# A change to a kernel

A Trainium2 kernel in raw Bass. Each change is traced through the code before it is run; then its result is given, and at the end why.

## The inputs

From the reference program:

~~~python
kernel_name = 'mk_adaln_d1_jaxref_r8_e971c3'
~~~

The reference program's inputs, by name, type and shape:

~~~text
L0_attn_x: float32 [1, 2048, 256]
L0_attn_w_qa: float32 [256, 96]
L0_attn_q_a_norm_w: float32 [96]
L0_attn_w_qb: float32 [96, 3072]
L0_attn_w_kva: float32 [256, 128]
L0_attn_kv_a_norm_w: float32 [64]
L0_attn_w_kvb: float32 [64, 4096]
L0_attn_w_o: float32 [2048, 256]
L0_ffn_w_gate: float32 [256, 8]
L0_ffn_wi_0: float32 [8, 256, 128]
L0_ffn_wi_1: float32 [8, 256, 128]
L0_ffn_wo: float32 [8, 128, 256]
L0_c: float32 [1, 256]
L0_wmod: float32 [256, 1536]
~~~

## The kernel

This version passes the check below. Parts that the changes do not touch are left out, as marked.

~~~python
import math
from contextlib import ExitStack
import numpy as np
import concourse.bass as bass
import concourse.mybir as mybir
F32 = mybir.dt.float32
F32R = mybir.dt.float32r
BF16 = mybir.dt.bfloat16
F16 = mybir.dt.float16
U32 = mybir.dt.uint32
ACT = mybir.ActivationFunctionType
ALU = mybir.AluOpType
AXX = mybir.AxisListType.X
P = 128
S, D = 2048, 256
H, QL, KVL = 16, 96, 64
DN, DR, DV = 128, 64, 128
E, M = 8, 128
NT = S // P
NP = H // 2
KD = D // P
BT = 4
NB = NT // BT
BW = BT * P
SCALE = 1.0 / math.sqrt(DN + DR)
LN_EPS, RMS_EPS = 1e-5, 1e-6
# ... lines 27 to 32 left out
FIRST = []
# ... lines 34 to 37 left out
NC = len(CHUNKS)
FIRST.append(NC)
S_RING, P_RING, PT_RING, MX_RING = 5, 8, 5, 8
# ... lines 41 to 65 left out
    turn, at = divmod(s - FIRST[1], NC)
# ... lines 67 to 81 left out
def adaln_block_kernel(nc, x, w_qa, q_norm, w_qb, w_kva, kv_norm, w_kvb, w_o, w_gate, wi_0, wi_1, wo, c, wmod,
                       cos_t, sin_t, cos_k, sin_k, out):
    stack = ExitStack()
    def sb(scope, name, shape, dt=F32):
        return scope.enter_context(nc.sbuf_tensor(name, shape, dt))
    def sem(name):
        return stack.enter_context(nc.semaphore(name))
    with stack:
        bank = [stack.enter_context(nc.psum_tensor(f"bank{n}", [P, BW], F32)) for n in range(8)]
        lat = sb(stack, "lat", [P, NT, H * KVL])
        w_vo = sb(stack, "w_vo", [P, NP, D])
        rowsum = sb(stack, "rowsum", [P, NT, H + 2, 4])
        ident = sb(stack, "ident", [P, P])
        gates = sb(stack, "gates", [P, 2, D])
        modc = sb(stack, "modc", [P, 4, KD])
        neg_half = sb(stack, "neg_half", [P, 2 * BT])
        turnstile = sb(stack, "turnstile", [P, 1])
# ... lines 99 to 110 left out
        wq_dram = nc.dram_tensor("wq_parts", (2, NP + 1, QL, 3 * P), F32, kind="Internal").ap()
# ... lines 112 to 115 left out
def prepare(nc, sb, sem, k):
    bank, lat, ident, modc, gates, neg_half = k["bank"], k["lat"], k["ident"], k["modc"], k["gates"], k["neg_half"]
    turnstile = k["turnstile"]
    w_vo, wq_dram, values, ident16, mask16 = k["w_vo"], k["wq_dram"], k["values"], k["ident16"], k["mask16"]
    kt = [(k["kt_a_hi"], k["kt_a_lo"]), (k["kt_b_hi"], k["kt_b_lo"]), (k["ql_hi"], k["ql_lo"])]
    with ExitStack() as own:
        flat = lat[:, :, :].rearrange("p t n -> p (t n)")
# ... lines 123 to 130 left out
        xs = sb(own, "xs", [P, NT, D])
# ... lines 132 to 142 left out
        stats = sb(own, "stats", [P, BT, 6])
        mv = sb(own, "mv", [P, BT, 2])
        rstd = sb(own, "rstd", [P, BT])
# ... lines 146 to 151 left out
        xn = xn_place[:, 0:BT * D].rearrange("p (t n) -> p t n", t=BT)
        qn = xn_place[:, BT * D:BT * (D + QL)].rearrange("p (t n) -> p t n", t=BT)
        ht = ht_place.rearrange("p (k n) -> p k n", k=KD)
# ... lines 155 to 178 left out
        for at, hd in ((KVL, 0), (P, 1)):
            moves += [(at, 0, even[:, :, hd], 1.0), (at, 1, odd[:, :, hd], 1.0)]
        for at, hd in ((2 * P, 1), (2 * P + DR, 0)):
# ... lines 182 to 190 left out
        with nc.Block() as block:
# ... lines 192 to 359 left out
            def _(pe):
# ... lines 361 to 388 left out
                for g in range(2):
                    for j in range(8):
                        last = pe.matmul(bank[g][0:QL, j * KVL:j * KVL + KVL], wqb_t[:, 8 * g + j, :], wk_t[:, 8 * g + j, :],
# ... lines 392 to 394 left out
                for n in range(NP // 2):
                    for j in range(4):
                        h = 4 * n + j
                        last = pe.matmul(bank[2 + n][(h % 2) * KVL:(h % 2) * KVL + KVL, (j // 2) * D:(j // 2) * D + D],
# ... lines 399 to 403 left out
                with pe.Fori(0, NB) as b:
                    pe.wait_ge(xn_ok, b * BT + BT)
                    for kd in range(KD):
                        for t in range(BT):
                            last = pe.transpose(bank[kd][:, t * P:t * P + P], xn[:, t, kd * P:kd * P + P], ident[:, :])
                        last.then_inc(xt_mm, 1)
                    pe.wait_ge(ht_ok, b * KD + KD)
                    for t in range(BT):
                        for kd in range(KD):
                            last = pe.matmul(bank[2 + t][:, 0:QL + KVL + DR], ht[:, kd, t * P:t * P + P], wa[:, kd, :],
# ... lines 414 to 416 left out
                    for n, at in enumerate((0, KVL)):
                        for t in range(BT):
                            last = pe.transpose(bank[6 + n][:, t * P:t * P + P], kk[:, t, at:at + P], ident[:, :])
                        last.then_inc(kk_mm, 1)
                    for t in range(BT):
                        last = pe.transpose(bank[0][0:QL, t * P:t * P + P], qn[:, t, :], ident[:, :])
                    last.then_inc(kk_mm, 1)
def attend(nc, sb, sem, k):
    bank, lat, rowsum, ident, wq_dram, values = k["bank"], k["lat"], k["rowsum"], k["ident"], k["wq_dram"], k["values"]
# ... lines 426 to 430 left out
    with ExitStack() as own:
        wq = [sb(own, f"wq_pair_{p}", [QL, 3 * P], F32R) for p in ("hi", "lo")]
# ... lines 433 to 465 left out
        def query_products(pe, g, part, use):
            w = [wq[p][:, part * P:part * P + P] for p in range(2)]
            x = [ql[p][:, g].rearrange("p t n -> p (t n)") for p in range(2)]
            for n, (a, b) in enumerate(((0, 0), (0, 1), (1, 0))):
                last = pe.matmul(bank_of(use)[:, :], w[a], x[b], start=(n == 0), stop=(n == 2))
            last.then_inc(use_done, 1)
        ROT, PLAIN = (slice(DR, P), slice(0, DR)), (slice(0, DR), slice(DR, P))
        def query_cosine(dve, g, part, use):
            at = slice(g * BW, g * BW + BW)
# ... lines 475 to 482 left out
        def query_sum(dve, hd):
            dve.tensor_tensor(out=qf[ROT[hd], hd, :], in0=qf[ROT[hd], hd, :], in1=qs[ROT[hd], :], op=ALU.add).then_inc(q_sum, 1)
        def query_high(act, g, hd, n):
            act.wait_ge(q_sum, n * 2 + (hd + 1))
            act.activation(q_hi[:, g % 2, hd, :], qf[:, hd, :], ACT.Copy).then_inc(q_hi_ok, 1)
        def query_low(pool, g, hd, n):
            pool.wait_ge(q_hi_ok, n * 2 + (hd + 1))
            pool.tensor_tensor(out=q_lo[:, g % 2, hd, :], in0=qf[:, hd, :], in1=q_hi[:, g % 2, hd, :].bitcast(F32),
                               op=ALU.subtract).then_inc(q_lo_ok, 1)
        with nc.Block() as block:
            @block.sync
            def _(sp):
                for part in range(2):
                    sp.dma_start(wq[part][:, :].bitcast(F32), wq_dram[part, 0]).then_inc(wq_in, 16)
                with sp.Fori(0, NP) as hp:
                    sp.wait_ge(use_done, hp * NU + (BASE_USES + USE["q", NG - 2, 2] + 1))
                    for part in range(2):
                        sp.dma_start(wq[part][:, :].bitcast(F32),
                                     wq_dram[part, bass.ds(hp + 1, 1)].rearrange("g p n -> (g p) n")).then_inc(wq_in, 16)
                sp.wait_ge(wq_in, 32 * (NP + 1))
            @block.gpsimd
            def _(pool):
                pool.memset(rowsum[:, :, :, :], 0.0).then_inc(zeroed, 1)
                for hd in range(2):
                    query_low(pool, 0, hd, 0)
                def low_parts(hp, s):
# ... lines 509 to 511 left out
                    pool.tensor_tensor(out=pt_lo[:, s % PT_RING, 0:n], in0=full, in1=cut(full),
                                       op=ALU.subtract).then_inc(low_ok["p"], 1)
# ... lines 514 to 516 left out
                with pool.Fori(0, NP) as hp:
# ... lines 518 to 525 left out
            def _(act):
                act.sem_inc(exp_done, CREDIT)
                act.sem_inc(bank_read["a"], CREDIT)
# ... lines 529 to 534 left out
                def exponentials(hp, s):
# ... lines 536 to 541 left out
                    act.activation(probs[:, s % P_RING, 0:n * P], s_bank[s % S_RING][:, 0:n * P], ACT.Exp,
                                   bias=shift[:, item % MX_RING:item % MX_RING + 1],
                                   accum_out=rowsum[:, i, h, c:c + 1] if hp is None else
                                   rowsum[:, i, bass.ds(hp * 2 + (2 * ahead + h), 1), c]).then_inc(exp_done, 1)
                def evacuate(hp, s):
# ... lines 547 to 549 left out
                    act.activation(pt[:, s % PT_RING, 0:n * P], bank_of(u)[:, 0:n * P], ACT.Copy).then_inc(bank_read["a"], 1)
# ... lines 551 to 563 left out
                with act.Fori(0, NP) as hp:
# ... lines 565 to 576 left out
            def _(dve):
                dve.sem_inc(bank_read["v"], CREDIT)
                dve.sem_inc(sum_read, 1)
# ... lines 580 to 586 left out
                def maximum(hp, item):
                    slot, chunks = item % MX_RING, chunks_of(item)
                    for s in chunks:
# ... lines 590 to 592 left out
                        if len(chunks) > 1:
                            dve.tensor_reduce(out=mx[:, slot, c:c + 1], in_=of, axis=AXX, op=ALU.max).then_inc(chunk_max, 1)
                        else:
                            dve.tensor_reduce(out=nmx[:, slot:slot + 1], in_=of, axis=AXX, op=ALU.max,
                                              negate=True).then_inc(row_max, 1)
                    if len(chunks) > 1:
                        ahead, s = divmod(chunks[-1], NC)
                        dve.wait_ge(chunk_max, count((ahead * len(MANY) + MANY.index(s) + 1), hp, len(MANY)))
                        dve.tensor_reduce(out=nmx[:, slot:slot + 1], in_=mx[:, slot, 0:len(chunks)], axis=AXX, op=ALU.max,
                                          negate=True).then_inc(row_max, 1)
                    dve.wait_ge(row_max, count(item + 1, hp, NI))
                    dve.tensor_scalar(shift[:, slot:slot + 1], nmx[:, slot:slot + 1], P_SHIFT, None, ALU.add).then_inc(max_ok, 1)
                def move(hp, item):
                    for s in chunks_of(item):
# ... lines 607 to 612 left out
                        if low_on_vector(s):
                            wait_read(dve, hp, u)
                            dve.tensor_tensor(out=pt_lo[:, s % PT_RING, 0:n * P], in0=full, in1=cut(full),
                                              op=ALU.subtract).then_inc(low_ok["v"], 1)
# ... lines 617 to 620 left out
                with dve.Fori(0, NP) as hp:
                    for r in ROUNDS:
# ... lines 623 to 631 left out
                        dve.tensor_reduce(out=lat[:, i, bass.ds(hp * (2 * KVL) + h * KVL, KVL)],
                                          in_=o_bank[:, 0:2 * KVL].rearrange("p (a n) -> p n a", a=2), axis=AXX,
                                          op=ALU.add).then_inc(sum_read, 1)
# ... lines 635 to 640 left out
            def _(pe):
                pe.sem_inc(use_done, CREDIT)
                pe.sem_inc(pv_done, CREDIT)
# ... lines 644 to 651 left out
                def scores(hp, item):
# ... lines 653 to 658 left out
                    for s in chunks_of(item):
                        _, c, n = CHUNKS[s % NC]
                        to = s_bank[s % S_RING]
                        cols = max(n * P, 2 * P)
                        at = slice(c * BW, c * BW + cols)
                        keys = [kt_hi[h][:, at], kt_lo[h][:, at]]
                        diagonal = s == chunks_of(item)[-1]
                        pe.wait_ge(exp_done, count(CREDIT + s - S_RING + 1, hp, NC))
                        for m, (a, b) in enumerate(((0, 0), (0, 1), (1, 0))):
                            last = pe.matmul(to[:, 0:cols], q[a], keys[b], start=(m == 0), stop=(m == 2 and not diagonal))
                        if diagonal:
                            last = pe.matmul(to[:, (n - 1) * P:n * P], ident16[:, :], mask16[:, :], start=False, stop=True)
                        last.then_inc(sc_done, 1)
                def transpose(hp, s):
                    u, n = use_of(s), CHUNKS[s % NC][2]
                    pe.wait_ge(exp_done, count(CREDIT + s + 1, hp, NC))
                    if not (hp is None and s < 2):
                        wait_read(pe, hp, u - 2)
                    for j in range(n):
                        last = pe.transpose(bank_of(u)[:, j * P:j * P + P], probs[:, s % P_RING, j * P:j * P + P], ident[:, :])
                    last.then_inc(use_done, 1)
                def weigh(hp, s):
                    item, c, n = CHUNKS[s]
                    e = "v" if low_on_vector(s) else "p"
                    pe.wait_ge(low_ok[e], hp * LOWS[e] + lows(e, s + 1))
                    if s == FIRST[item]:
                        pe.wait_ge(sum_read, hp * NI + (item + 1))
                    for j in range(n):
                        key = 4 * c + j
                        high = cut(pt[:, s % PT_RING, j * P:j * P + P])
                        end = s == FIRST[item + 1] - 1 and j == n - 1
                        pe.matmul(o_bank[:, 0:2 * KVL], high, values[:, key, :], start=(c == 0 and j == 0), stop=False)
                        last = pe.matmul(o_bank[:, 0:KVL], pt_lo[:, s % PT_RING, j * P:j * P + P], values[:, key, 0:KVL],
                                         start=False, stop=end)
                    last.then_inc(pv_done, 1)
# ... lines 694 to 697 left out
                with pe.Fori(0, NP) as hp:
                    for r in ROUNDS:
                        scores(hp, r)
                        new, old = chunks_of(r - 1), chunks_of(r - 2)
                        while new or old:
                            for s in new[:2]:
                                transpose(hp, s)
                            for s in old[:2]:
                                weigh(hp, s)
                            new, old = new[2:], old[2:]
                        for c, part in prep_parts(r):
                            if c == NG - 1 and part == 0:
                                pe.wait_ge(wq_in, hp * 32 + 64)
                            use = USE["q", c, part]
                            wait_read(pe, hp, use - 2)
                            query_products(pe, (c + 1) % NG, part, use)
def cut(a):
# ... lines 715 to 736 stand in the diff
        top = sb(own, "top", [P, BT, 8])
        top_at = sb(own, "top_at", [P, BT, 8], U32)
        top_f = sb(own, "top_f", [P, BT, 2])
        gap = sb(own, "gap", [P, BT])
        ratio = sb(own, "ratio", [P, BT])
# ... lines 742 to 929 stand in the diff
    inv = (np.float32(1.0) / np.float32(10000.0) ** (np.arange(0, DR, 2, dtype=np.float32) / np.float32(DR))).astype(np.float32)
    freqs = np.outer(np.arange(S, dtype=np.float32), inv).astype(np.float32)
    emb = np.concatenate((freqs, freqs), -1)
    return np.cos(emb).astype(np.float32), np.sin(emb).astype(np.float32)
def kernel(**inputs):
    import concourse.bacc as bacc
    from concourse.bass_utils import run_bass_kernel_spmd
    nc = bacc.Bacc("TRN2", target_bir_lowering=False, num_devices=1)
    cos, sin = rotary_tables()
    signs = np.where(np.arange(DR) % 2 == 0, np.float32(-1), np.float32(1))
# ... lines 940 to 944 left out
    out = nc.dram_tensor("out_0", (1, S, D), F32, kind="ExternalOutput").ap()
# ... lines 946 to 948 left out
~~~

## The check

Each version is built for the chip and then run in the instruction-level simulator with its race detector on. The run must end, and the outputs must be finite and agree with the reference within bounds. A version can fail by a data race, a semaphore race, a deadlock, NaN or inf, wrong values, a read of memory that it has not written, or a refusal by the build. The simulator fills memory that was never written with NaN and refuses most reads of bytes that still belong to an earlier tile. The race detector takes semaphore waits and drains, with what follows from them, as order. Queue order serves between TensorE's matmuls and transposes, except in the row-tile case below; on another engine it does not order a compute instruction's write after an earlier compute instruction's read, whatever the distance. It also counts as data races, when nothing orders them, two engines on one PSUM bank and 32-partition quadrant, reads included; two matmuls from different row tiles of one tiling mode into one bank and quadrant; and two Pool instructions in which different Q7 cores both read or both write the same 16 partitions, the cores being counted from each operand's start partition. A wait on an engine's compute instruction covers its earlier compute instructions. Most reads of SBUF or PSUM bytes last written under another tensor's name are refused, padding included.

## Change 1, to the kernel above

~~~diff
--- before.py
+++ after.py
@@ -715,22 +715,35 @@
     return a.bitcast(BF16).rearrange("p (n e) -> p n e", e=2)[:, :, 1]
 def experts(nc, sb, sem, k):
     bank, lat, rowsum, ident, gates = k["bank"], k["lat"], k["rowsum"], k["ident"], k["gates"]
-    modc, neg_half, w_vo, turnstile = k["modc"], k["neg_half"], k["w_vo"], k["turnstile"]
+    modc, neg_half, turnstile = k["modc"], k["neg_half"], k["turnstile"]
+    up_bank = ((bank[0], bank[1]), (bank[6], bank[7]))
+    down_bank, front_bank = bank[2:4], bank[4:6]
     with ExitStack() as own:
         xs = sb(own, "xs_again", [P, NT, D])
-        wi = [sb(own, f"wi_{n}", [P, KD, E, M]) for n in range(2)]
-        wo = sb(own, "wo_sb", [P, E, D])
+        w_vo = k["w_vo"]
+        wvo_hi = sb(own, "wvo_hi", [P, NP, D], F32R)
+        wvo_lo = sb(own, "wvo_lo", [P, NP, D], F32R)
+        wi_hi = [sb(own, f"wi_{n}_hi", [P, KD, E, M], F32R) for n in range(2)]
+        wi_lo = [sb(own, f"wi_{n}_lo", [P, KD, E, M], F32R) for n in range(2)]
+        wo_hi = sb(own, "wo_hi", [P, E, D], F32R)
+        wo_lo = sb(own, "wo_lo", [P, E, D], F32R)
+        wo = w_vo
         wg = sb(own, "wg", [P, KD, E])
-        den = sb(own, "den", [P, BT, H])
-        rden = sb(own, "rden", [P, BT, H])
+        rden = sb(own, "rden", [P, NT, H])
         lat_n = sb(own, "lat_n", [P, 2, H, KVL])
-        lat_t = sb(own, "lat_t", [P, 2, NP, P])
-        y = sb(own, "y", [P, BT, D])
+        lat_hi = sb(own, "lat_hi", [P, NP, P], F32R)
+        lat_lo = sb(own, "lat_lo", [P, NP, P], F32R)
         stats = sb(own, "stats2", [P, BT, 6])
         mv = sb(own, "mv2", [P, BT, 2])
         rstd = sb(own, "rstd2", [P, BT])
         xn = sb(own, "xn2", [P, BT, D])
         ht = sb(own, "ht2", [P, KD, BW])
+        ht_hi = sb(own, "ht2_hi", [P, KD, BW], F32R)
+        ht_lo = sb(own, "ht2_lo", [P, KD, BW], F32R)
+        silu = sb(own, "expert_silu", [P, 2, BW])
+        stage = [xn[:, :, :].rearrange("p t (a m) -> p (t a) m", m=M), ht[:, :, :].rearrange("p k (a m) -> p (k a) m", m=M),
+                 silu[:, :, :].rearrange("p k (a m) -> p (k a) m", m=M)]
+        pieces = [(n, kd) for n in range(2) for kd in range(KD)]
         places = sb(own, "places", [P, E], mybir.dt.int32)
         placesf = sb(own, "placesf", [P, E])
         logits = sb(own, "logits", [P, BT, E])
@@ -742,188 +755,357 @@
         total = sb(own, "total", [P, BT])
         first_w = sb(own, "first_w", [P, BT])
         second_w = sb(own, "second_w", [P, BT])
+        route1 = sb(own, "route1", [P, BT, E])
+        route2 = sb(own, "route2", [P, BT, E])
         route = sb(own, "route", [P, BT, E])
-        route2 = sb(own, "route2", [P, BT, E])
-        silu = sb(own, "silu", [P, 2, BW])
-        inner = sb(own, "inner", [P, 2, BW])
-        names = ("x2_in wi_in wo_in wg_in place_i place_f wo_ok den_ok rden_ok latn_ok latt_mm latt_ok att_mm y_ok st2_ok mv2_ok "
-                 "var2_ok rstd2_ok xn2_ok xt2_mm ht2_ok lg_mm lg_ok top_ok at_ok gap_ok ratio_ok tot_ok w1_ok w2_ok topf_ok "
-                 "route_a route_ok up_mm silu_ok inner_ok down_mm down_read out_ok").split()
-        q = {n: sem(n) for n in names}
+        inner = silu
+        inner_hi = sb(own, "inner_hi", [P, 2, BW], F32R)
+        inner_lo = sb(own, "inner_lo", [P, 2, BW], F32R)
+        dma = {n: sem(n) for n in "x2_in wo_in wg_in out_ok".split()}
+        wi_in = [sem(f"wi_in_{i}") for i in range(len(pieces))]
+        place_i, place_f = sem("place_i"), sem("place_f")
+        whole_ok, w_hi, w_lo = sem("whole_ok"), sem("w_hi"), sem("w_lo")
+        den_ok, rden_ok, latn_ok = sem("den_ok"), sem("rden_ok"), sem("latn_ok")
+        flipped = sem("flipped")
+        lath_ok, latl_ok = sem("lath_ok"), sem("latl_ok")
+        att_mm, y_ok = sem("att_mm"), sem("y_ok")
+        st2_ok, mv2_ok, var2_ok, rstd2_ok, xn2_ok = (sem(n) for n in ("st2_ok", "mv2_ok", "var2_ok", "rstd2_ok", "xn2_ok"))
+        xt2_mm, ht2_ok, hth_ok, htl_ok = sem("xt2_mm"), sem("ht2_ok"), sem("hth_ok"), sem("htl_ok")
+        lg_mm, lg_ok, top_ok, gap_ok, at_ok, topf_ok = (sem(n) for n in ("lg_mm", "lg_ok", "top_ok", "gap_ok", "at_ok", "topf_ok"))
+        ratio_ok, tot_ok, w1_ok, w2_ok = sem("ratio_ok"), sem("tot_ok"), sem("w1_ok"), sem("w2_ok")
+        routes, route_ok = sem("routes"), sem("route_ok")
+        up_mm = sem("up_mm")
+        silu_ok = sem("silu_ok")
+        inner_ok = sem("inner_ok")
+        inh_ok, inl_ok = sem("inh_ok"), sem("inl_ok")
+        down_mm = sem("down_mm")
+        down_read = sem("down_read")
+        PASSES = ((0, 0), (0, 1), (1, 0))
+        front_tile = {e: e for e in range(BT)}
+        NORM_AT, LOGITS_AT = BT + 1, BT + 2
         with nc.Block() as block:
             @block.sync
             def _(sp):
-                sp.dma_start(xs[:, :, :], k["x"].rearrange("a (t p) d -> p (a t) d", p=P)).then_inc(q["x2_in"], 16)
-                sp.dma_start(wg[:, :, :], k["w_gate"].rearrange("(k p) e -> p k e", p=P)).then_inc(q["wg_in"], 16)
-                sp.dma_start(wo[:, :, :], k["wo"].rearrange("e p d -> p e d")).then_inc(q["wo_in"], 16)
-                for n, w in enumerate(("wi_0", "wi_1")):
-                    for kd in range(KD):
-                        sp.dma_start(wi[n][:, kd], k[w].rearrange("e (k p) m -> k p e m", p=P)[kd]).then_inc(q["wi_in"], 16)
+                sp.dma_start(xs[:, :, :], k["x"].rearrange("a (t p) d -> p (a t) d", p=P)).then_inc(dma["x2_in"], 16)
+                for i, (n, kd) in enumerate(pieces):
+                    if i == len(stage):
+                        sp.wait_ge(w_lo, 1)
+                        sp.dma_start(wo[:, :, :], k["wo"].rearrange("e p d -> p e d")).then_inc(dma["wo_in"], 16)
+                    if i >= len(stage):
+                        sp.wait_ge(w_lo, 2 + i - len(stage))
+                    sp.dma_start(stage[i % len(stage)], k[f"wi_{n}"].rearrange("e (k p) m -> k p e m", p=P)[kd]).then_inc(wi_in[i], 16)
+                sp.dma_start(wg[:, :, :], k["w_gate"].rearrange("(k p) e -> p k e", p=P)).then_inc(dma["wg_in"], 16)
                 rows = k["out"].rearrange("a (t p) d -> p (a t) d", p=P)
                 with sp.Fori(0, NB) as b:
-                    sp.wait_ge(q["down_read"], b * (BT * E) + BT * E)
-                    sp.dma_start(rows[:, bass.ds(b * BT, BT), :], y[:, :, :]).then_inc(q["out_ok"], 16)
-                sp.wait_ge(q["out_ok"], 16 * NB)
+                    sp.wait_ge(down_read, b * (BT * E) + (BT + BT * E))
+                    sp.dma_start(rows[:, bass.ds(b * BT, BT), :], xs[:, bass.ds(b * BT, BT), :]).then_inc(dma["out_ok"], 16)
+                sp.wait_ge(dma["out_ok"], 16 * NB)
             @block.gpsimd
             def _(pool):
-                pool.iota(places[:, :], pattern=[[1, E]], base=0, channel_multiplier=0).then_inc(q["place_i"], 1)
-                pool.wait_ge(q["place_i"], 1)
-                pool.tensor_copy(placesf[:, :], places[:, :]).then_inc(q["place_f"], 1)
-                pool.wait_ge(q["wo_in"], 16)
-                for e in range(E):
-                    pool.tensor_tensor(out=wo[:, e, :], in0=wo[:, e, :], in1=gates[:, 1, :], op=ALU.mult).then_inc(q["wo_ok"], 1)
-                with pool.Fori(0, NB) as b:
-                    pool.wait_ge(q["var2_ok"], b + 1)
-                    pool.tensor_tensor(out=rstd[:, :], in0=rstd[:, :], in1=neg_half[:, 0:BT], op=ALU.pow).then_inc(q["rstd2_ok"], 1)
+                pool.iota(places[:, :], pattern=[[1, E]], base=0, channel_multiplier=0).then_inc(place_i, 1)
+                pool.wait_ge(place_i, 1)
+                pool.tensor_copy(placesf[:, :], places[:, :]).then_inc(place_f, 1)
+                pool.wait_ge(rden_ok, 1)
+                with pool.Fori(0, NB) as f:
+                    for t in range(BT):
+                        pool.wait_ge(flipped, f * (2 * BT) + (2 * t + 2))
+                        tile = bass.ds(f * BT + t, 1)
+                        pool.tensor_tensor(out=lat_n[:, t % 2], in0=lat[:, tile, :].rearrange("p a (h n) -> p (a h) n", h=H),
+                                           in1=rden[:, tile, :].rearrange("p a h -> p (a h)").unsqueeze(2).to_broadcast([P, H, KVL]),
+                                           op=ALU.mult).then_inc(latn_ok, 1)
+                    pool.wait_ge(var2_ok, f + 1)
+                    pool.tensor_tensor(out=rstd[:, :], in0=rstd[:, :], in1=neg_half[:, 0:BT], op=ALU.pow).then_inc(rstd2_ok, 1)
             @block.scalar
             def _(act):
-                with act.Fori(0, NB) as b:
-                    for t in range(BT):
-                        for half in range(2):
-                            act.wait_ge(q["latt_mm"], b * 8 + (2 * t + half + 1))
-                            if t >= 2:
-                                act.wait_ge(q["att_mm"], b * BT + (t - 1))
-                            act.activation(lat_t[:, t % 2, 4 * half:4 * half + 4, :],
-                                           bank[half][:, :].rearrange("p (j n) -> p j n", n=P), ACT.Copy).then_inc(q["latt_ok"], 1)
+                def flip_high(f, t, first=False):
+                    if not (first and t == 0):
+                        act.wait_ge(att_mm, f * BT + t)
+                    for half in range(2):
+                        act.wait_ge(flipped, f * (2 * BT) + (4 + 2 * t + half + 1))
+                        act.activation(lat_hi[:, 4 * half:4 * half + 4, :].rearrange("p j n -> p (j n)"),
+                                       front_bank[half][:, :], ACT.Copy).then_inc(lath_ok, 1)
+                def normed(f):
                     for kd in range(KD):
-                        act.wait_ge(q["xt2_mm"], b * KD + (kd + 1))
-                        act.activation(ht[:, kd, :], bank[4 + kd][:, :], ACT.Identity, scale=modc[:, 3, kd:kd + 1],
-                                       bias=modc[:, 2, kd:kd + 1]).then_inc(q["ht2_ok"], 1)
-                    act.wait_ge(q["gap_ok"], b + 1)
-                    act.activation(ratio[:, :], gap[:, :], ACT.Exp).then_inc(q["ratio_ok"], 1)
+                        act.wait_ge(xt2_mm, f * KD + (kd + 1))
+                        act.activation(ht[:, kd, :], front_bank[kd][:, :], ACT.Identity, scale=modc[:, 3, kd:kd + 1],
+                                       bias=modc[:, 2, kd:kd + 1]).then_inc(ht2_ok, 1)
+                def normed_high(f):
+                    act.wait_ge(ht2_ok, f * KD + KD)
+                    for kd in range(KD):
+                        act.activation(ht_hi[:, kd, :], ht[:, kd, :], ACT.Copy).then_inc(hth_ok, 1)
+                def weight_ratio(f):
+                    act.wait_ge(gap_ok, f + 1)
+                    act.activation(ratio[:, :], gap[:, :], ACT.Exp).then_inc(ratio_ok, 1)
+                def expert_silu(b, e):
+                    act.wait_ge(up_mm, b * E + (e + 1))
+                    act.wait_ge(inl_ok, b * E + (e + 1))
+                    act.activation(silu[:, e % 2, :], up_bank[e % 2][0][:, :], ACT.Silu).then_inc(silu_ok, 1)
+                def expert_high(b, e):
+                    act.wait_ge(inner_ok, b * E + (2 + e + 1))
+                    act.wait_ge(down_mm, b * (BT * E) + BT * (e + 1))
+                    act.activation(inner_hi[:, e % 2, :], inner[:, e % 2, :], ACT.Copy).then_inc(inh_ok, 1)
+                def turn(b, last):
+                    f = b + 1
                     for e in range(E):
-                        act.wait_ge(q["up_mm"], b * E + (e + 1))
-                        if e >= 2:
-                            act.wait_ge(q["inner_ok"], b * E + (e - 1))
-                        act.activation(silu[:, e % 2, :], bank[(0, 6)[e % 2]][:, :], ACT.Silu).then_inc(q["silu_ok"], 1)
+                        if e in front_tile and not last:
+                            flip_high(f, front_tile[e])
+                        if e < E - 1:
+                            expert_silu(b, e + 1)
+                            if e == LOGITS_AT and not last:
+                                normed_high(f)
+                            expert_high(b, e + 1)
+                        elif not last:
+                            expert_silu(f, 0)
+                            expert_high(f, 0)
+                            weight_ratio(f)
+                        if e == NORM_AT and not last:
+                            normed(f)
+                act.activation(wvo_hi[:, :, :], w_vo[:, :, :], ACT.Copy).then_inc(w_hi, 1)
+                flip_high(0, 0, True)
+                for i, (n, kd) in enumerate(pieces):
+                    act.wait_ge(wi_in[i], 16)
+                    act.activation(wi_hi[n][:, kd], stage[i % len(stage)], ACT.Copy).then_inc(w_hi, 1)
+                    if i == 1:
+                        flip_high(0, 1, True)
+                flip_high(0, 2, True)
+                act.wait_ge(whole_ok, 1)
+                act.activation(wo_hi[:, :, :], wo[:, :, :], ACT.Copy).then_inc(w_hi, 1)
+                flip_high(0, 3, True)
+                normed(0)
+                normed_high(0)
+                weight_ratio(0)
+                expert_silu(0, 0)
+                expert_high(0, 0)
+                with act.Fori(0, NB - 1) as b:
+                    turn(b, False)
+                turn(NB - 1, True)
             @block.vector
             def _(dve):
-                dve.wait_ge(q["x2_in"], 16)
-                dve.wait_ge(q["place_f"], 1)
-                with dve.Fori(0, NB) as b:
-                    dve.tensor_reduce(out=den[:, :, :], in_=rowsum[:, bass.ds(b * BT, BT), 0:H, :], axis=AXX,
-                                      op=ALU.add).then_inc(q["den_ok"], 1)
-                    dve.wait_ge(q["den_ok"], b + 1)
-                    dve.reciprocal(rden[:, :, :], den[:, :, :]).then_inc(q["rden_ok"], 1)
-                    dve.wait_ge(q["rden_ok"], b + 1)
-                    for t in range(BT):
-                        if t >= 2:
-                            dve.wait_ge(q["latt_mm"], b * 8 + (2 * t - 2))
-                        dve.tensor_tensor(out=lat_n[:, t % 2], in0=lat[:, bass.ds(b * BT + t, 1), :].rearrange(
-                            "p a (h n) -> p (a h) n", h=H), in1=rden[:, t, :].unsqueeze(2).to_broadcast([P, H, KVL]),
-                            op=ALU.mult).then_inc(q["latn_ok"], 1)
-                    with_x = xs[:, bass.ds(b * BT, BT), :]
-                    for t in range(BT):
-                        dve.wait_ge(q["att_mm"], b * BT + (t + 1))
-                        dve.tensor_tensor(out=y[:, t, :], in0=bank[2 + t % 2][:, 0:D], in1=with_x[:, t, :],
-                                          op=ALU.add).then_inc(q["y_ok"], 1)
-                    for t in range(BT):
-                        dve.wait_ge(q["y_ok"], b * BT + (t + 1))
-                        dve.bn_stats(stats[:, t, :], y[:, t, :]).then_inc(q["st2_ok"], 1)
-                    dve.wait_ge(q["st2_ok"], b * BT + BT)
+                def flip_low(f, t, first=False):
+                    if not (first and t == 0):
+                        dve.wait_ge(att_mm, f * BT + t)
+                    for half in range(2):
+                        dve.wait_ge(lath_ok, f * (2 * BT) + (2 * t + half + 1))
+                        hi = lat_hi[:, 4 * half:4 * half + 4, :].rearrange("p j n -> p (j n)")
+                        dve.tensor_tensor(out=lat_lo[:, 4 * half:4 * half + 4, :].rearrange("p j n -> p (j n)"),
+                                          in0=front_bank[half][:, :], in1=hi.bitcast(F32), op=ALU.subtract).then_inc(latl_ok, 1)
+                def add_attention(f, t):
+                    tile = xs[:, bass.ds(f * BT + t, 1), :].rearrange("p a d -> p (a d)")
+                    dve.wait_ge(att_mm, f * BT + (t + 1))
+                    dve.tensor_tensor(out=tile, in0=front_bank[0][:, 0:D], in1=tile, op=ALU.add).then_inc(y_ok, 1)
+                    dve.wait_ge(y_ok, f * BT + (t + 1))
                     dve.memset(turnstile[:, :], 0.0)
-                    for t in range(BT):
-                        dve.bn_aggr(mv[:, t, :], stats[:, t, :]).then_inc(q["mv2_ok"], 1)
-                    dve.wait_ge(q["mv2_ok"], b * BT + BT)
-                    dve.tensor_scalar(rstd[:, :], mv[:, :, 1], LN_EPS, None, ALU.add).then_inc(q["var2_ok"], 1)
-                    dve.wait_ge(q["rstd2_ok"], b + 1)
-                    for t in range(BT):
-                        dve.tensor_scalar(xn[:, t, :], y[:, t, :], mv[:, t, 0:1], rstd[:, t:t + 1], ALU.subtract,
-                                          ALU.mult).then_inc(q["xn2_ok"], 1)
-                    dve.wait_ge(q["lg_mm"], b + 1)
-                    dve.tensor_copy(logits[:, :, :], bank[3][:, 0:BT * E].rearrange("p (t e) -> p t e", e=E)).then_inc(q["lg_ok"], 1)
-                    dve.wait_ge(q["lg_ok"], b + 1)
+                    dve.bn_stats(stats[:, t, :], tile).then_inc(st2_ok, 1)
+                def normalise(f):
+                    dve.wait_ge(st2_ok, f * BT + BT)
                     dve.memset(turnstile[:, :], 0.0)
                     for t in range(BT):
-                        dve.max(top[:, t, :], logits[:, t, :]).then_inc(q["top_ok"], 1)
-                    dve.wait_ge(q["top_ok"], b * BT + BT)
-                    dve.tensor_tensor(out=gap[:, :], in0=top[:, :, 1], in1=top[:, :, 0], op=ALU.subtract).then_inc(q["gap_ok"], 1)
-                    for t in range(BT):
-                        dve.max_index(top_at[:, t, :], top[:, t, :], logits[:, t, :]).then_inc(q["at_ok"], 1)
-                    dve.wait_ge(q["at_ok"], b * BT + BT)
-                    dve.tensor_copy(top_f[:, :, :], top_at[:, :, 0:2]).then_inc(q["topf_ok"], 1)
-                    dve.wait_ge(q["ratio_ok"], b + 1)
-                    dve.tensor_scalar(total[:, :], ratio[:, :], 1.0, None, ALU.add).then_inc(q["tot_ok"], 1)
-                    dve.wait_ge(q["tot_ok"], b + 1)
-                    dve.reciprocal(first_w[:, :], total[:, :]).then_inc(q["w1_ok"], 1)
-                    dve.wait_ge(q["w1_ok"], b + 1)
-                    dve.tensor_tensor(out=second_w[:, :], in0=ratio[:, :], in1=first_w[:, :], op=ALU.mult).then_inc(q["w2_ok"], 1)
-                    dve.wait_ge(q["topf_ok"], b + 1)
-                    dve.wait_ge(q["w2_ok"], b + 1)
-                    for t in range(BT):
-                        for n, (to, w) in enumerate(((route, first_w), (route2, second_w))):
+                        dve.bn_aggr(mv[:, t, :], stats[:, t, :]).then_inc(mv2_ok, 1)
+                    dve.wait_ge(mv2_ok, f * BT + BT)
+                    dve.tensor_scalar(rstd[:, :], mv[:, :, 1], LN_EPS, None, ALU.add).then_inc(var2_ok, 1)
+                    dve.wait_ge(rstd2_ok, f + 1)
+                    for t in range(BT):
+                        tile = xs[:, bass.ds(f * BT + t, 1), :].rearrange("p a d -> p (a d)")
+                        dve.tensor_scalar(xn[:, t, :], tile, mv[:, t, 0:1], rstd[:, t:t + 1], ALU.subtract,
+                                          ALU.mult).then_inc(xn2_ok, 1)
+                def normed_low(f):
+                    for kd in range(KD):
+                        dve.wait_ge(hth_ok, f * KD + (kd + 1))
+                        dve.tensor_tensor(out=ht_lo[:, kd, :], in0=ht[:, kd, :], in1=ht_hi[:, kd, :].bitcast(F32),
+                                          op=ALU.subtract).then_inc(htl_ok, 1)
+                def choose(f):
+                    dve.wait_ge(lg_mm, f + 1)
+                    dve.tensor_copy(logits[:, :, :], front_bank[0][:, 0:BT * E].rearrange("p (t e) -> p t e", e=E)).then_inc(lg_ok, 1)
+                    dve.wait_ge(lg_ok, f + 1)
+                    dve.memset(turnstile[:, :], 0.0)
+                    for t in range(BT):
+                        dve.max(top[:, t, :], logits[:, t, :]).then_inc(top_ok, 1)
+                    dve.wait_ge(top_ok, f * BT + BT)
+                    dve.tensor_tensor(out=gap[:, :], in0=top[:, :, 1], in1=top[:, :, 0], op=ALU.subtract).then_inc(gap_ok, 1)
+                    for t in range(BT):
+                        dve.max_index(top_at[:, t, :], top[:, t, :], logits[:, t, :]).then_inc(at_ok, 1)
+                    dve.wait_ge(at_ok, f * BT + BT)
+                    dve.tensor_copy(top_f[:, :, :], top_at[:, :, 0:2]).then_inc(topf_ok, 1)
+                def weigh(f):
+                    dve.wait_ge(ratio_ok, f + 1)
+                    dve.tensor_scalar(total[:, :], ratio[:, :], 1.0, None, ALU.add).then_inc(tot_ok, 1)
+                    dve.wait_ge(tot_ok, f + 1)
+                    dve.reciprocal(first_w[:, :], total[:, :]).then_inc(w1_ok, 1)
+                    dve.wait_ge(w1_ok, f + 1)
+                    dve.tensor_tensor(out=second_w[:, :], in0=ratio[:, :], in1=first_w[:, :], op=ALU.mult).then_inc(w2_ok, 1)
+                    dve.wait_ge(topf_ok, f + 1)
+                    dve.wait_ge(w2_ok, f + 1)
+                    for t in range(BT):
+                        for n, (to, w) in enumerate(((route1, first_w), (route2, second_w))):
                             dve.tensor_scalar(to[:, t, :], placesf[:, :], top_f[:, t, n:n + 1], w[:, t:t + 1], ALU.is_equal,
-                                              ALU.mult).then_inc(q["route_a"], 1)
-                    dve.wait_ge(q["route_a"], b * (2 * BT) + 2 * BT)
-                    dve.tensor_tensor(out=route[:, :, :], in0=route[:, :, :], in1=route2[:, :, :], op=ALU.add).then_inc(q["route_ok"], 1)
-                    dve.wait_ge(q["route_ok"], b + 1)
+                                              ALU.mult).then_inc(routes, 1)
+                    dve.wait_ge(routes, f * (2 * BT) + 2 * BT)
+                    dve.tensor_tensor(out=route[:, :, :], in0=route1[:, :, :], in1=route2[:, :, :], op=ALU.add).then_inc(route_ok, 1)
+                def expert_inner(b, e):
+                    dve.wait_ge(silu_ok, b * E + (e + 1))
+                    dve.tensor_tensor(out=inner[:, e % 2, :], in0=silu[:, e % 2, :], in1=up_bank[e % 2][1][:, :],
+                                      op=ALU.mult).then_inc(inner_ok, 1)
+                def expert_low(b, e):
+                    dve.wait_ge(inh_ok, b * E + (e + 1))
+                    dve.tensor_tensor(out=inner_lo[:, e % 2, :], in0=inner[:, e % 2, :], in1=inner_hi[:, e % 2, :].bitcast(F32),
+                                      op=ALU.subtract).then_inc(inl_ok, 1)
+                def expert_add(b, e):
+                    for t in range(BT):
+                        tile = xs[:, bass.ds(b * BT + t, 1), :].rearrange("p a d -> p (a d)")
+                        dve.wait_ge(down_mm, b * (BT * E) + (2 * BT + BT * e + t + 1))
+                        dve.scalar_tensor_tensor(out=tile, in0=down_bank[t // 2][:, (t % 2) * D:(t % 2) * D + D],
+                                                 scalar=route[:, t, e:e + 1], in1=tile, op0=ALU.mult,
+                                                 op1=ALU.add).then_inc(down_read, 1)
+                def turn(b, last):
+                    f = b + 1
+                    dve.wait_ge(route_ok, f)
                     for e in range(E):
-                        dve.wait_ge(q["silu_ok"], b * E + (e + 1))
-                        dve.tensor_tensor(out=inner[:, e % 2, :], in0=silu[:, e % 2, :], in1=bank[(1, 7)[e % 2]][:, :],
-                                          op=ALU.mult).then_inc(q["inner_ok"], 1)
-                        for t in range(BT):
-                            dve.wait_ge(q["down_mm"], b * (BT * E) + (BT * e + t + 1))
-                            dve.scalar_tensor_tensor(out=y[:, t, :], in0=bank[2 + t][:, 0:D], scalar=route[:, t, e:e + 1],
-                                                     in1=y[:, t, :], op0=ALU.mult, op1=ALU.add).then_inc(q["down_read"], 1)
-                    dve.wait_ge(q["out_ok"], b * 16 + 16)
+                        if e in front_tile and not last:
+                            flip_low(f, front_tile[e])
+                        if e < E - 1:
+                            expert_inner(b, e + 1)
+                            if e == LOGITS_AT and not last:
+                                normed_low(f)
+                            expert_low(b, e + 1)
+                        elif not last:
+                            expert_inner(f, 0)
+                            expert_low(f, 0)
+                        if e in front_tile and not last:
+                            add_attention(f, front_tile[e])
+                        expert_add(b, e)
+                        if e == NORM_AT - 1 and not last:
+                            normalise(f)
+                        if e == LOGITS_AT and not last:
+                            choose(f)
+                    if not last:
+                        weigh(f)
+                dve.sem_inc(inner_ok, 2)
+                dve.sem_inc(inl_ok, 2)
+                dve.sem_inc(down_read, BT)
+                dve.tensor_reduce(out=rden[:, :, :], in_=rowsum[:, :, 0:H, :], axis=AXX, op=ALU.add).then_inc(den_ok, 1)
+                dve.wait_ge(den_ok, 1)
+                dve.reciprocal(rden[:, :, :], rden[:, :, :]).then_inc(rden_ok, 1)
+                dve.wait_ge(w_hi, 1)
+                dve.tensor_tensor(out=wvo_lo[:, :, :], in0=w_vo[:, :, :], in1=wvo_hi[:, :, :].bitcast(F32),
+                                  op=ALU.subtract).then_inc(w_lo, 1)
+                flip_low(0, 0, True)
+                dve.wait_ge(dma["wo_in"], 16)
+                dve.tensor_tensor(out=wo[:, :, :], in0=wo[:, :, :],
+                                  in1=gates[:, 1:2, :].to_broadcast([P, E, D]), op=ALU.mult).then_inc(whole_ok, 1)
+                dve.wait_ge(dma["x2_in"], 16)
+                add_attention(0, 0)
+                for n in range(2):
+                    flip_low(0, n + 1, True)
+                    for kd in range(KD):
+                        i = pieces.index((n, kd))
+                        dve.wait_ge(w_hi, 2 + i)
+                        dve.tensor_tensor(out=wi_lo[n][:, kd], in0=stage[i % len(stage)], in1=wi_hi[n][:, kd].bitcast(F32),
+                                          op=ALU.subtract).then_inc(w_lo, 1)
+                    add_attention(0, n + 1)
+                dve.wait_ge(w_hi, 6)
+                dve.tensor_tensor(out=wo_lo[:, :, :], in0=wo[:, :, :], in1=wo_hi[:, :, :].bitcast(F32),
+                                  op=ALU.subtract).then_inc(w_lo, 1)
+                flip_low(0, 3, True)
+                add_attention(0, 3)
+                normalise(0)
+                normed_low(0)
+                dve.wait_ge(place_f, 1)
+                choose(0)
+                expert_inner(0, 0)
+                expert_low(0, 0)
+                weigh(0)
+                with dve.Fori(0, NB - 1) as b:
+                    turn(b, False)
+                turn(NB - 1, True)
             @block.tensor
             def _(pe):
-                pe.wait_ge(q["wg_in"], 16)
-                pe.wait_ge(q["wi_in"], 16 * 2 * KD)
-                pe.wait_ge(q["wo_ok"], E)
-                with pe.Fori(0, NB) as b:
-                    def flip(t):
-                        pe.wait_ge(q["latn_ok"], b * BT + (t + 1))
-                        flat = lat_n[:, t % 2].rearrange("p h n -> p (h n)")
-                        for half in range(2):
-                            if t >= 1:
-                                pe.wait_ge(q["latt_ok"], b * 8 + (2 * t - 1 + half))
-                            for j in range(4):
-                                at = (4 * half + j) * P
-                                last = pe.transpose(bank[half][:, j * P:j * P + P], flat[:, at:at + P], ident[:, :])
-                            last.then_inc(q["latt_mm"], 1)
-                    def project(t):
-                        pe.wait_ge(q["latt_ok"], b * 8 + (2 * t + 2))
-                        if t >= 2:
-                            pe.wait_ge(q["y_ok"], b * BT + (t - 1))
-                        for g in range(NP):
-                            last = pe.matmul(bank[2 + t % 2][:, 0:D], lat_t[:, t % 2, g, :], w_vo[:, g, :], start=(g == 0),
-                                             stop=(g == NP - 1))
-                        last.then_inc(q["att_mm"], 1)
-                    for t in range(BT):
-                        flip(t)
-                        project(t)
-                    pe.wait_ge(q["xn2_ok"], b * BT + BT)
+                def flip(f, t):
+                    pe.wait_ge(latn_ok, f * BT + (t + 1))
+                    if t > 0:
+                        pe.wait_ge(y_ok, f * BT + t)
+                    flat = lat_n[:, t % 2].rearrange("p h n -> p (h n)")
+                    for half in range(2):
+                        for j in range(4):
+                            at = (4 * half + j) * P
+                            last = pe.transpose(front_bank[half][:, j * P:j * P + P], flat[:, at:at + P], ident[:, :])
+                        last.then_inc(flipped, 1)
+                def project(f, t):
+                    pe.wait_ge(lath_ok, f * (2 * BT) + (2 * t + 2))
+                    pe.wait_ge(latl_ok, f * (2 * BT) + (2 * t + 2))
+                    for g in range(NP):
+                        for a, w in PASSES:
+                            last = pe.matmul(front_bank[0][:, 0:D], (lat_hi, lat_lo)[a][:, g, :], (wvo_hi, wvo_lo)[w][:, g, :],
+                                             start=(g == 0 and a == w), stop=(g == NP - 1 and a == 1))
+                    last.then_inc(att_mm, 1)
+                def flip_normed(f):
+                    pe.wait_ge(xn2_ok, f * BT + BT)
                     for kd in range(KD):
                         for t in range(BT):
-                            last = pe.transpose(bank[4 + kd][:, t * P:t * P + P], xn[:, t, kd * P:kd * P + P], ident[:, :])
-                        last.then_inc(q["xt2_mm"], 1)
-                    pe.wait_ge(q["ht2_ok"], b * KD + KD)
+                            last = pe.transpose(front_bank[kd][:, t * P:t * P + P], xn[:, t, kd * P:kd * P + P], ident[:, :])
+                        last.then_inc(xt2_mm, 1)
+                def gate(f):
+                    pe.wait_ge(ht2_ok, f * KD + KD)
                     for t in range(BT):
                         for kd in range(KD):
-                            last = pe.matmul(bank[3][:, t * E:t * E + E], ht[:, kd, t * P:t * P + P], wg[:, kd, :],
+                            last = pe.matmul(front_bank[0][:, t * E:t * E + E], ht[:, kd, t * P:t * P + P], wg[:, kd, :],
                                              start=(kd == 0), stop=(kd == KD - 1))
-                    last.then_inc(q["lg_mm"], 1)
-                    def up(e):
-                        if e >= 2:
-                            pe.wait_ge(q["inner_ok"], b * E + (e - 1))
-                        for n in range(2):
-                            for kd in range(KD):
-                                last = pe.matmul(bank[((0, 6)[e % 2], (1, 7)[e % 2])[n]][:, :], wi[n][:, kd, e, :], ht[:, kd, :],
-                                                 start=(kd == 0), stop=(kd == KD - 1))
-                        last.then_inc(q["up_mm"], 1)
-                    up(0)
+                    last.then_inc(lg_mm, 1)
+                def up(b, e):
+                    if e == 0:
+                        pe.wait_ge(hth_ok, b * KD + KD)
+                        pe.wait_ge(htl_ok, b * KD + KD)
+                    pe.wait_ge(inner_ok, b * E + (e + 1))
+                    for n in range(2):
+                        for kd in range(KD):
+                            for w, x in PASSES:
+                                last = pe.matmul(up_bank[e % 2][n][:, :], (wi_hi, wi_lo)[w][n][:, kd, e, :],
+                                                 (ht_hi, ht_lo)[x][:, kd, :], start=(kd == 0 and w == x),
+                                                 stop=(kd == KD - 1 and w == 1))
+                    last.then_inc(up_mm, 1)
+                def down(b, e):
+                    pe.wait_ge(inh_ok, b * E + (e + 1))
+                    pe.wait_ge(inl_ok, b * E + (2 + e + 1))
+                    for t in range(BT):
+                        if t % 2 == 0:
+                            pe.wait_ge(down_read, b * (BT * E) + (BT * e + t + 2))
+                        to = down_bank[t // 2][:, (t % 2) * D:(t % 2) * D + D]
+                        for a, w in PASSES:
+                            last = pe.matmul(to, (inner_hi, inner_lo)[a][:, e % 2, t * P:t * P + P], (wo_hi, wo_lo)[w][:, e, :],
+                                             start=(a == w), stop=(a == 1))
+                        last.then_inc(down_mm, 1)
+                def turn(b, last):
+                    f = b + 1
                     for e in range(E):
-                        if e + 1 < E:
-                            up(e + 1)
-                        pe.wait_ge(q["inner_ok"], b * E + (e + 1))
-                        for t in range(BT):
-                            if e >= 1:
-                                pe.wait_ge(q["down_read"], b * (BT * E) + (BT * (e - 1) + t + 1))
-                            else:
-                                pe.wait_ge(q["lg_ok"], b + 1)
-                            pe.matmul(bank[2 + t][:, 0:D], inner[:, e % 2, t * P:t * P + P], wo[:, e, :], start=True,
-                                      stop=True).then_inc(q["down_mm"], 1)
+                        if e in front_tile and not last:
+                            if front_tile[e] == 0:
+                                pe.wait_ge(lg_ok, f)
+                            flip(f, front_tile[e])
+                        if e < E - 1:
+                            up(b, e + 1)
+                        elif not last:
+                            up(f, 0)
+                        if e in front_tile and not last:
+                            project(f, front_tile[e])
+                        if e == NORM_AT and not last:
+                            flip_normed(f)
+                        if e == LOGITS_AT and not last:
+                            gate(f)
+                        down(b, e)
+                pe.sem_inc(flipped, 4)
+                pe.sem_inc(down_mm, 2 * BT)
+                for t in range(BT):
+                    flip(0, t)
+                    if t == 0:
+                        pe.wait_ge(w_lo, 1)
+                    project(0, t)
+                flip_normed(0)
+                pe.wait_ge(dma["wg_in"], 16)
+                gate(0)
+                pe.wait_ge(w_lo, 2 + 2 * KD)
+                up(0, 0)
+                with pe.Fori(0, NB - 1) as b:
+                    turn(b, False)
+                turn(NB - 1, True)
 NAMES = ["L0_attn_x", "L0_attn_w_qa", "L0_attn_q_a_norm_w", "L0_attn_w_qb", "L0_attn_w_kva", "L0_attn_kv_a_norm_w",
          "L0_attn_w_kvb", "L0_attn_w_o", "L0_ffn_w_gate", "L0_ffn_wi_0", "L0_ffn_wi_1", "L0_ffn_wo", "L0_c", "L0_wmod"]
 def rotary_tables():
~~~

### Trace

1. The diff, hunk by hunk.
- Hunk 1: names `up_bank` = (0,1),(6,7), `down_bank` = 2,3, `front_bank` = 4,5. Adds F32R hi/lo pairs for `wvo`, `wi`, `wo`, `lat`, `ht`. `wo` aliases `w_vo`. `stage` = views of `xn`, `ht`, `silu`. `rden` covers NT. `y`, `den`, `lat_t` are removed.
- Hunk 2: `inner = silu`, plus `inner_hi/lo`, `route1` and new semaphores. The ACT, DVE and PE programs become a software pipeline over b, f = b+1. The output is built in `xs`, and the `lat_n` multiply moves to Pool.

2. SBUF space, bytes per partition. `xs` 16384; `wvo` pair 16384; `wi` four × 8192 = 32768; `wo` pair 16384; `rden` 1024; `lat_n` 8192; `lat` pair 8192; `xn`, `ht`, `ht_hi`, `ht_lo`, `silu` 20480; `inner` pair 8192; small tiles about 1200. Subtotal about 129200. Printed outer tensors: `lat` 65536, `w_vo` 8192, `rowsum` 4608, `ident` 512, `gates` 2048, small about 70, so 80966. Total about 210200. The Trainium skill, "SBUF — State Buffer", gives about 208 KiB usable = 212992, leaving about 2800 bytes. Lines 99 to 110 are left out, so whether other tensors are still live here is not shown.

3. Staging DMAs. Pieces 0,1,2 go to `xn`, `ht`, `silu`; each view is [P, 8, 128], matching the source. For i=3, `sp.wait_ge(w_lo, 1)` precedes the load of `wo` into `w_vo`. The `wvo_lo` subtract gives w_lo=1 and waited `w_hi, 1`, so both readers of `w_vo` are done. Piece 3 into `xn` waits `w_lo, 2`, the `wi_lo` of piece 0, which waited `w_hi, 2`. Later writers of the stages: `normalise(0)` waits `st2_ok, 4`, a later DVE instruction than every `wi_lo`. `normed(0)` follows through `xn2_ok` and `xt2_mm`. `expert_silu(0,0)` waits `up_mm, 1`, and `up(0,0)` follows `w_lo, 6`. All three overwrites are ordered.

4. Does the prologue cycle? ACT: w_hi 1, `flip_high(0,0)`, pieces 0,1 (w_hi 2,3), `flip_high(0,1)` needing att_mm 1 and flipped 7. PE `flip(0,1)` needs `y_ok, 1` from `add_attention(0,0)`. On DVE that follows `wo_in` (needs w_lo 1, already given) and att_mm 1 (latl 2, given by `flip_low(0,0)`). Piece 3 needs w_lo 2, produced after `flip_low(0,1)`, which needs lath 4, produced by ACT before piece 2. `w_hi, 6` follows `flip_high(0,2)`, needing y_ok 2, which DVE gives after n=0. `flip_low(0,2)` needs lath 6, after piece 3 on ACT, which has w_lo 2. Every wait can be met.

5. Pool. `flipped` has credit 4, and tile T waits 2T+2. T=0 waits 2, T=1 waits 4, T=2 waits 6 = flips of tile 0, the last reader of slot 0. The counts agree. The waits for 2 and 4 are both met by the single `sem_inc(flipped, 4)`. The passing code uses `sem_inc(..., CREDIT)` credits, but whether a wait strictly inside one step is flagged is not stated; the Trainium skill does not say. `rstd`: `var2_ok` then pow then `rstd2_ok`. The next write waits `mv2_ok`, later on DVE than the earlier `xn` ops.

6. Front banks. `flip(f,t>0)` waits `y_ok`, covering `add_attention` and the earlier `flip_low` reads. `flip(f,0)` waits `lg_ok, f`, the logits copy from bank 4. Bank 5 was last read by `normed(f-1)`, and `gate` waited `ht2_ok`, so it is closed. ACT reads bank 5 (half 1) while DVE reads bank 4 after lath of half 0: different banks. `project` waits lath and latl, `flip_normed` waits `xn2_ok` (after `add_attention`), `gate` waits `ht2_ok`. No two engines meet on a bank.

7. Accumulation flags. In PASSES `a == w` holds only for (0,0), so each group starts once. In `down`, the t=1 group starts in bank 2 after the t=0 group has finished; only bits clear and the data stays.

8. Down banks: can DVE read while PE writes the same bank? `down(b,e)` writes t=0 then t=1 into `down_bank[0]`, columns 0:256 and 256:512. PE waits only at `t % 2 == 0`. `down_mm` has credit 8 and gains one per t. For b=0, e=0: t=0 brings it to 9, t=1 to 10. `expert_add(0,0)` t=0 waits `down_mm, 2*BT + 0 + 0 + 1` = 9, then reads `down_bank[0][:, 0:256]` on all 128 partitions. PE's t=1 matmuls write `down_bank[0][:, 256:512]` with no wait, straight after t=0. Does an earlier DVE wait already cover 10? Before it in turn 0, e=0: `flip_low(1,0)`, `expert_inner(0,1)`, `expert_low(0,1)`, `add_attention(1,0)`. PE order is `flip`, `up(0,1)`, `project(1,0)`, `down(0,0)`, so att_mm 5 and up_mm 2 precede `down(0,0)`. `expert_low(0,1)` waits inh 2, from `expert_high(0,1)`, which waits `down_mm` at BT*(1+1) = 8, the credit only. None of them covers 10. In the other direction, PE's t=1 cannot be after the DVE read, since its only wait is `down_read, 2`, met by the credit of 4. The Trainium skill, "PSUM — Partial Sum Buffer", states that different columns of one bank and quadrant still collide. The pair is unordered, and t=2 against t=3 repeats it in bank 3 (wait 11, write 12). The passing code gave each t its own bank, `bank[2 + t]`.

9. The same place later. b=1, e=3, t=0 waits 32+8+12+1 = 53 while 54 is the write to the same bank. At b=3, e=7, t=2 waits 96+8+28+3 = 135 against 136. The write-after-read side holds: t=0 waits `down_read` at 4e+2 with credit 4, that is reads t=0,1 of the previous expert.

10. Remaining places. `expert_silu(b,e)` waits `inl_ok` at e+1 with credit 2, so up to low(e-2), the last reader of the slot. `expert_high` waits down(e-2) complete. `up` waits `inner_ok` at e+1 with credit 2, so inner(e-2). `normed_high(f)` at e=6 follows `expert_silu(b,7)`, which waits `up(b,7)`, the last reader of `ht_hi`. `weigh(f)` writes `route` after `routes`, later on DVE than `expert_add(b,7)`. The in-place `xs` updates of consecutive experts are chained by `down_mm` and `down_read`: t=0,1 by the wait at t=0, t=2,3 by the wait at t=2. The store waits 32b+36, all adds of block b. The F32R outputs from ACT and DVE resemble `q_hi`, whose dtype line is left out.

11. Weighing. The conflict of step 8 has no ordering wait on any schedule and first arises at b=0, e=0, after a prologue that traced clean. A space refusal would come earlier, but the printed sum fits with about 2.7 KiB spare and depends on lines left out. The wait inside the `flipped` credit is only a possibility. The forecast is a data race: DVE reading bank 2 for t=0 while PE writes t=1 into it.

Verdict before the run: it fails with a data race (chance of passing: 6 in 100).

### Result

The version failed with a data race.

~~~text
PsumBankConflict: PSUM bank conflict (core 0): DVE READ(bank2) and the earlier PE WRITE(bank2) both use PSUM bank 2, partitions 0-31, and nothing orders them: the earlier instruction is PE instruction #9458 and engine DVE is only synchronized with PE instructions through #9455.
Prior Instruction I-6788 :  PE Matmult out=[dt.float32@bank2_set+256:[[512, 128], [1, 256]]] in=[dt.float32r@wo_hi_set:[[2048, 128], [1, 256]], dt.float32r@inner_lo_set+128:[[1024, 128], [1, 128]]] start_tensor_calc=False stop_tensor_calc=True tile_size=(128, 128) tile_position=(0, 0)  update:S[down_mm]++1
Current Instruction I-6112 : DVE TensorScalarPtr out=[dt.float32@xs_again_set:R[DVE_tmp_6110][[4096, 128], [1, 256]]] in=[dt.float32@bank2_set:[[512, 128], [1, 256]], dt.float32@route_set:[[32, 128], [1, 1]], dt.float32@xs_again_set:R[DVE_tmp_6110][[4096, 128], [1, 256]]] op0=AluOpType.mult reverse0=False op1=AluOpType.add reverse1=False apply_transpose=False is_tensor_scalar_addr=False is_scalar_tensor_tensor=True is_tensor_tensor_scan=False negate_second_output=False  update:S[down_read]++1
~~~

## Trying a fix

Step 8 found this fault: PE #9458 is the last t=1 pass (`inner_lo` with `wo_hi`, bank2 +256), while DVE, synchronized through #9455, reads bank2 for t=0. `expert_add` must wait for both tiles of a bank; PE's even-tile `down_read` wait already covers the other direction.

~~~diff
--- before.py
+++ after.py
@@ -953,5 +953,5 @@
                     for t in range(BT):
                         tile = xs[:, bass.ds(b * BT + t, 1), :].rearrange("p a d -> p (a d)")
-                        dve.wait_ge(down_mm, b * (BT * E) + (2 * BT + BT * e + t + 1))
+                        dve.wait_ge(down_mm, b * (BT * E) + (2 * BT + BT * e + t - t % 2 + 2))
                         dve.scalar_tensor_tensor(out=tile, in0=down_bank[t // 2][:, (t % 2) * D:(t % 2) * D + D],
                                                  scalar=route[:, t, e:e + 1], in1=tile, op0=ALU.mult,
~~~

At b=0, e=0 the waits become 10, 10, 12, 12, so each read follows both groups in its bank. PE needs no read between those two groups, so no cycle arises, and its next write waits for both reads. The final wait, 136, equals the final count. No space or semaphore is added. The remaining risk is a later fault that this early one hid; the other shared banks and slots recount clean. Chance of passing: 87 in 100.

The patched version passed the check.

The run confirms that the raised `down_mm` wait closes the conflict and that no later fault was hidden behind it; the patched version was not run on a chip. It cures the fault. Given up is the overlap of the t=0 read with t=1's matmuls, and of t=2's with t=3's. PE could instead wait before each odd tile for the `down_read` of the even tile just written, at the price of more waits in `down`; that form was not run.

## Why change 1 failed

The deciding rule comes from the Trainium skill, "PSUM — Partial Sum Buffer": two engines on one bank and quadrant collide even at disjoint columns. Before the change each t had its own `bank[2 + t]`, so a wait for its own tile was enough. A chip would be harmed whenever the read and the write overlap in time, which nothing prevents: that page reports `PSUM_COLLISION` and wrong data for colliding readers.

The trace in hindsight. Step 8 decided it, with the right pair and counts (9 against 10, 11 against 12); step 9's 53/54 and 135/136 recount correctly. One reason in step 8 is inexact: `down_read, 2` is not the only wait ahead of t=1, since `down(0, 0)` opens with waits for `inh_ok` 1 and `inl_ok` 3. Both are met by the prologue's `expert_high(0, 0)` and `expert_low(0, 0)`, before the read, so the conclusion stands.

Step 2 rested on left-out lines 99 to 110, and step 10's F32R remark on a left-out dtype. The failing version was built and ran, which settles both for the build. Step 5's doubt about waits of 2 and 4 inside `sem_inc(flipped, 4)` is settled for the checker only: the patched version keeps those lines.

To carry over. When a change packs two output tiles into the same quadrants of one PSUM bank, check that each read by another engine is ordered against the matmuls of both tiles, not only against those of its own columns. Either the reader's count covers the other tile's matmuls, or the writer waits for the read before it starts them. Per-tile waits carried over from a one-bank-per-tile layout leave the first tile's read unordered against the second tile's matmuls unless the writer has such a wait.
